# A change to a kernel

A Trainium2 kernel in Tile. Each change is traced through the code before it is run; then its result is given, and at the end why.

## The inputs

From the reference program:

~~~python
kernel_name = 'mk_macaron_d1_jaxref_r4_b155b3'
~~~

The reference program's inputs, by name, type and shape:

~~~text
L0_attn_x: float32 [4, 2048, 256]
L0_attn_Wq: float32 [256, 256]
L0_attn_Wk: float32 [256, 256]
L0_attn_Wv: float32 [256, 256]
L0_attn_Wr: float32 [256, 64]
L0_attn_Wo: float32 [256, 256]
L0_ffn_gate_w: float32 [8, 256]
L0_ffn_w1: float32 [8, 256, 256]
L0_ffn_w2: float32 [8, 256, 256]
~~~

## The kernel

This version passes the check below. Parts that the changes do not touch are left out, as marked.

~~~python
import math
from contextlib import ExitStack
import numpy as np
import concourse.bass as bass
import concourse.tile as tile
from concourse import mybir
from concourse._compat import with_exitstack
F32 = mybir.dt.float32
BF16 = mybir.dt.bfloat16
U32 = mybir.dt.uint32
AF = mybir.ActivationFunctionType
ALU = mybir.AluOpType
# ... lines 13 to 15 left out
P = 128
E = 256
H, D, K = 16, 16, 4
HG = 4
NG = H // HG
NF = D // 2
NX, FF = 8, 256
# ... lines 23 to 25 left out
GW = 3 * HG * D + HG * K
# ... lines 27 to 31 left out
C_ID, C_TRI, C_BLK, C_LT, C_CAUSAL, C_ROW, C_COL, C_ROPE = 0, 128, 256, 384, 512, 640, 768, 769
# ... lines 33 to 50 left out
        self.engine, self.clock, self.fixed, self.column = engine, clock, fixed, column
        self.end = 0.0
    def add(self, cost):
        self.end = max(self.end, self.clock.now) + cost
# ... lines 55 to 64 left out
        self.now = 0.0
# ... lines 66 to 80 left out
):
    nc = tc.nc
    N = x.shape[0]
    S = N // B
    NT = N // P
    TB = S // P
    NI = S // 512
    TPR = NT // 16
    CAP = math.ceil(N / NX)
    ST = CAP // P
    cpool = ctx.enter_context(tc.tile_pool(name="const", bufs=1))
    dpool = ctx.enter_context(tc.tile_pool(name="dram", bufs=1, space=DRAM))
    cst = cpool.tile([P, C_END], F32, name="cst")
    nc.sync.dma_start(out=cst, in_=consts)
    ident = cst[:, C_ID:C_TRI]
    tri = cst[:, C_TRI:C_BLK]
# ... lines 97 to 104 left out
    ones = cpool.tile([P, P], F32, name="ones")
    nc.vector.memset(ones, 1.0)
    eps = cpool.tile([P, 1], F32, name="eps")
# ... lines 108 to 112 left out
    normed = dpool.tile([N + CAP, E], F32, name="normed")
    x_1 = dpool.tile([N + CAP, E], F32, name="x_1")
    x_2 = [dpool.tile([S, E], F32, name=f"x_2_{b}") for b in range(B)]
    def rows(ap, t, n):
        return ap[t * P : (t + n) * P, :].rearrange("(t p) d -> p t d", p=P)
    def bcast(ap, shape):
        return ap.to_broadcast(shape)
    def experts(source, dst, base):
        GQ = min(4, ST)
        CH = 16
# ... lines 123 to 126 left out
        ) as psum:
            def bank(tag, shape=[P, 512]):
                return psum.tile(shape, F32, name=f"ps_{tag}", tag=tag, bufs=2)
            w1 = pool.tile([P, 2, NX * FF], F32, name="w1")
            w2 = pool.tile([P, 2, NX, E], F32, name="w2")
            wg = pool.tile([P, 2, NX], F32, name="wg")
            nc.scalar.dma_start(out=wg, in_=w_gate.rearrange("(c p) e -> p c e", p=P))
            logits = psum.tile(full, F32, name="logits")
            prob = pool.tile(full, F32, name="prob")
            parts = [pool.tile(full, BF16, name=f"part_{i}") for i in range(3)]
            by_row = pool.tile([P, TPR, 16, NX], F32, name="by_row")
            def begin(t):
                xs = pool.tile([P, 4, E], F32, name="xs", tag="xs", bufs=5)
                nc.sync.dma_start(out=xs, in_=source(t, 4))
                stats = pool.tile([P, 4, 6], F32, name="stats", tag="stats", bufs=2)
                mv = pool.tile([P, 4, 2], F32, name="mv", tag="mv", bufs=3)
                for i in range(4):
                    nc.vector.bn_stats(out=stats[:, i, :], in_=xs[:, i, :])
                    nc.vector.bn_aggr(out=mv[:, i, :], in_=stats[:, i, :])
                rstd = pool.tile([P, 4], F32, name="rstd", tag="rstd", bufs=3)
                nc.scalar.activation(rstd, mv[:, :, 1], AF.Sqrt, bias=eps)
                return xs, mv, rstd
            def finish(t, xs, mv, rstd):
# ... lines 150 to 154 left out
                xn = pool.tile([P, 4, E], F32, name="xn", tag="xn", bufs=4)
                xnT = pool.tile([P, 2, 512], F32, name="xnT", tag="xnT", bufs=2)
                for j in range(4):
                    if j % 2:
                        nc.gpsimd.tensor_scalar(
                            xn[:, j, :], xs[:, j, :], rstd[:, j : j + 1], shift[:, j : j + 1],
                            ALU.mult, ALU.add,
                        )
                    else:
                        nc.scalar.activation(
                            xn[:, j, :], xs[:, j, :], AF.Identity,
                            bias=shift[:, j : j + 1], scale=rstd[:, j : j + 1],
                        )
                nc.sync.dma_start(out=rows(normed, t, 4), in_=xn)
                for i in range(0, 4, 2):
                    ps = bank("t", [P, 2, 2 * P])
                    for j in range(2):
                        for c in range(2):
                            nc.tensor.transpose(
                                ps[:, c, j * P : (j + 1) * P],
                                xn[:, i + j, c * P : (c + 1) * P], ident,
                            )
                    nc.scalar.copy(xnT[:, :, i * P : (i + 2) * P], ps)
                ps = bank("h")
# ... lines 179 to 190 left out
            def rank(c):
                some = [P, CH, NX]
                pc = prob[:, c : c + CH, :]
                one = pool.tile([P, CH], F32, name="one", tag="one", bufs=2)
                nc.vector.tensor_reduce(one, logits[:, c : c + CH, :], AX.X, ALU.max)
                nc.vector.tensor_tensor(
                    pc, logits[:, c : c + CH, :], bcast(one.unsqueeze(2), some), ALU.subtract
                )
                nc.scalar.activation(pc, pc, AF.Exp)
                nc.vector.tensor_reduce(one, pc, AX.X, ALU.add)
                nc.vector.reciprocal(one, one)
                nc.vector.tensor_tensor(pc, pc, bcast(one.unsqueeze(2), some), ALU.mult)
                ahead = pool.tile([P, CH, NX, NX], F32, name="ahead", tag="ahead", bufs=2)
                held = pool.tile([P, CH, NX, NX], F32, name="held", tag="held", bufs=2)
                for e in range(NX):
                    nc.vector.tensor_tensor(
                        ahead[:, :, 0 : e + 1, e], bcast(pc[:, :, e : e + 1], [P, CH, e + 1]),
                        pc[:, :, 0 : e + 1], ALU.is_gt,
                    )
                    if e + 1 < NX:
                        nc.vector.tensor_tensor(
                            ahead[:, :, e + 1 : NX, e],
                            bcast(pc[:, :, e : e + 1], [P, CH, NX - e - 1]),
                            pc[:, :, e + 1 : NX], ALU.is_ge,
                        )
                nc.gpsimd.tensor_tensor(
                    held, ahead, bcast(pc.unsqueeze(2), [P, CH, NX, NX]), ALU.mult
                )
                place = pool.tile(some, F32, name="place", tag="place", bufs=2)
                nc.vector.tensor_reduce(place, ahead, AX.X, ALU.add)
                rest = pool.tile(some, F32, name="rest", tag="rest", bufs=2)
                nc.gpsimd.tensor_scalar(rest, pc, 0.5, 0.0, ALU.mult, ALU.add)
                for i in range(3):
                    part = parts[i][:, c : c + CH, :]
                    nc.gpsimd.tensor_copy(part, rest)
                    if i < 2:
                        nc.gpsimd.tensor_tensor(rest, rest, part, ALU.subtract)
                sel = pool.tile(some, F32, name="sel", tag="sel", bufs=2)
                nc.vector.tensor_reduce(sel, held, AX.X, ALU.add)
# ... lines 230 to 234 left out
                nc.vector.tensor_tensor(
                    by_row[:, :, c // TPR : (c + CH) // TPR, :].rearrange("p g r e -> p r g e"),
# ... lines 237 to 239 left out
            begun, flat = begin(0), None
            for t in range(0, NT, 4):
                now, begun = begun, begin(t + 4) if t + 4 < NT else None
                flat_t = finish(t, *now)
                if flat is not None:
                    spread(*flat)
                flat = flat_t
                if t and t % CH == 0:
                    rank(t - CH)
            spread(*flat)
            rank(NT - CH)
            nc.scalar.dma_start(out=w1, in_=w_1.rearrange("(c p) f -> p c f", p=P))
            nc.scalar.dma_start(out=w2, in_=w_2.rearrange("(c p) e d -> p c e d", p=P))
            if base is not None:
                zero = pool.tile([P, ST, E], F32, name="zero")
                nc.gpsimd.memset(zero, 0.0)
                for to in (normed, x_1, out):
                    nc.scalar.dma_start(
                        out=to[N : N + CAP, :].rearrange("(t p) d -> p t d", p=P), in_=zero
                    )
                for t in range(0, NT, 8):
                    nc.sync.dma_start(out=dst[t * P : (t + 8) * P, :], in_=base(t, 8))
            W = TPR * P
            ranked = pool.tile([P, W], F32, name="ranked")
            ps = bank("h")
            for g in range(TPR):
                nc.tensor.transpose(
                    ps[:, g * P : (g + 1) * P], by_row[:, g].rearrange("p r e -> p (r e)"), ident
                )
            nc.vector.tensor_copy(ranked, ps[:, 0:W])
# ... lines 270 to 272 left out
            for i in range(14):
# ... lines 274 to 289 left out
                nxt = pool.tile([P, 1], F32, name="least", tag="least", bufs=2)
# ... lines 291 to 294 left out
            kept = pool.tile([P, W], F32, name="kept")
# ... lines 296 to 304 left out
            room = pool.tile([P, 1], F32, name="room")
# ... lines 306 to 309 left out
            slot = pool.tile([P, W], F32, name="slot")
# ... lines 311 to 356 left out
                    at = pool.tile([P, CH, P], BF16, name="at", tag="at", bufs=3)
# ... lines 358 to 403 left out
            def turn(n):
                if n >= len(groups):
                    return
                xT = pool.tile([P, 2, GQ * P], F32, name="xT", tag="xT", bufs=2)
                xg = taken.pop(n)
                for i in range(0, GQ, 2):
                    ps = bank("t", [P, 2, 2 * P])
                    for j in range(2):
                        for c in range(2):
                            nc.tensor.transpose(
                                ps[:, c, j * P : (j + 1) * P], xg[i + j][:, c * P : (c + 1) * P], ident
                            )
                    nc.scalar.copy(xT[:, :, i * P : (i + 2) * P], ps)
                taken[n] = xT
            def hidden(n):
                if n >= len(groups):
                    return
                e, _ = groups[n]
# ... lines 422 to 451 left out
            def add(e, at, y, where):
                inst = nc.gpsimd.indirect_dma_start(
# ... lines 454 to 460 left out
                if mine and not final:
                    tc.declare_no_dep(
                        inst, group=f"{dst_name}_{e}", reason="rows of one expert are distinct"
                    )
                others = mine if final else added.get(e - 1, []) if not mine else []
                for o in others:
                    tc.add_manual_dep(
# ... lines 468 to 481 left out
            for n, (e, g) in enumerate(groups):
# ... lines 483 to 485 left out
                turn(n + 1)
                output(n)
                hidden(n + 1)
                for _ in range(-(-7 * GQ // ST)):
                    more()
    def attention():
        pool = actx.enter_context(tc.tile_pool(name="att", bufs=1))
        ps_rg = actx.enter_context(tc.tile_pool(name="ps_rg", bufs=1, space=PSUM))
# ... lines 494 to 501 stand in the diff
        for s in (slot_q, slot_k, slot_m):
            nc.gpsimd.memset(s, 0.0)
        nc.gpsimd.memset(slot_k[:, :, :, 0:1], 1.0)
# ... lines 505 to 513 stand in the diff
        clock = Clock()
        vec = Metered(nc.vector, clock, 0.08, 1.2e-3)
        act = Metered(nc.scalar, clock, 0.18, 0.8e-3)
        gps = Metered(nc.gpsimd, clock, 0.15, 1.95e-3)
        seqs = {}
        outs = {}
        BANKS = {"sc": 2, "mx": 3}
        turn_of = ["sc", "mx", "mx", "sc", "mx"]
        gaps = {"steps": False, "free": True}
        def bank(name, tag="mx"):
            if not gaps["steps"]:
# ... lines 525 to 617 stand in the diff
            yield
            act.activation(n3, n3, AF.Exp)
            yield
            vec.tensor_reduce(one, n3, AX.X, ALU.add)
            vec.reciprocal(one, one)
# ... lines 623 to 651 stand in the diff
            yield
            vec.tensor_tensor(over, base, pos, ALU.is_gt)
            yield
            vec.tensor_tensor(base, base, over, ALU.subtract)
# ... lines 656 to 668 stand in the diff
                    ang, bcast(base_q, wide), bcast(inv_f.unsqueeze(1), wide), ALU.mult
                )
                angles.append((ang, turn))
                yield
            for ang, turn in angles:
                act.activation(turn, ang, AF.Identity, bias=rounding, scale=0.5 / math.pi)
                yield
            for ang, turn in angles:
# ... lines 677 to 680 left out
                vec.scalar_tensor_tensor(ang, turn, -TWO_PI_LO, ang, ALU.mult, ALU.add)
# ... lines 682 to 684 left out
            for ang, turn in angles:
                act.activation(turn, ang, AF.Abs)
                yield
            yield "bank"
# ... lines 689 to 715 stand in the diff
                for weight, eng, tag in ((node_q, gps, "n"), (over_q, vec, "o")):
                    prod = pool.tile(wide, F32, name="prod", tag=f"prod_{tag}", bufs=2)
                    eng.tensor_tensor(prod, trig, bcast(weight, wide), ALU.mult)
                    got.append((prod, eng))
                yield
                for prod, eng in got:
                    four = prod.rearrange("p (h k) f -> p h (k f)", k=K)
# ... lines 723 to 726 left out
                    one = pool.tile(thin, F32, name="got", tag=f"got{len(sums)}", bufs=2)
# ... lines 728 to 738 left out
            gps.tensor_tensor(a, a, d, ALU.subtract)
            gps.tensor_tensor(a, a, c_p, ALU.add)
            vec.tensor_tensor(e, e, f, ALU.add)
            yield
# ... lines 743 to 749 stand in the diff
                to = slot[:, :, :, 1 : D + 1].rearrange("p t h (a f) -> p (t h) a f", a=2)
                eng.tensor_tensor(t[:, :, 0, :], z[:, :, 1, :], e, ALU.mult)
                yield
                eng.tensor_tensor(t[:, :, 1, :], z[:, :, 0, :], e, ALU.mult)
                yield
                eng.tensor_tensor(z, z, bcast(a.unsqueeze(2), both), ALU.mult)
                yield
                eng.tensor_tensor(to[:, :, 0, :], z[:, :, 0, :], t[:, :, 0, :], ALU.subtract)
# ... lines 758 to 761 left out
            for s, slot, tag in ((0, slot_q, "qT"), (1, slot_k, "kT")):
                yield "bank"
                ps = bank("ps_t")
                for i in range(4):
                    nc.tensor.transpose(
                        ps[:, i * P : (i + 1) * P],
                        slot[:, i].rearrange("p h w -> p (h w)"), ident,
                    )
# ... lines 770 to 778 stand in the diff
            shape = [P, 4 * HG, K, D]
            gps.tensor_tensor(
                vn.rearrange("p t h (k d) -> p (t h) k d", k=K),
                bcast(u["v"][:, t : t + 4].rearrange("p t h d -> p (t h) d").unsqueeze(2), shape),
                bcast(
                    u["share"][:, t : t + 4].rearrange("p t h k -> p (t h) k").unsqueeze(3), shape
                ),
                ALU.mult,
            )
            u["vn"].append(vn)
            yield
        def pieces(ib, at):
            if at == "two":
                return [(4 * ib + 1, P, 3 * P, 0), (4 * ib + 3, 3 * P, P, 3 * P)]
            if at == "one":
                return [(4 * ib + 2, 2 * P, 2 * P, 0)]
            return [(at, 0, 512, 0)]
# ... lines 796 to 801 left out
        def blocks(t, of):
# ... lines 803 to 852 left out
        def maximum(u, ib, ats, pair):
            q = u["qT"][ib]
            parts = []
# ... lines 856 to 899 left out
        def normalise(u, ib, of):
            nq = u["node"][:, 4 * ib : 4 * ib + 4]
            for n, t in ((2, of[2]), (0, of[0]), (1, of[1])):
# ... lines 903 to 934 left out
                one = pool.tile([P, 8, D], F32, name="sum_n", tag="sum_n", bufs=2)
# ... lines 936 to 950 left out
        def project(b, ib):
            o = outs.pop((b, ib))
            xs = pool.tile([P, 4, E], F32, name="xs_o", tag="xs_o")
            nc.sync.dma_start(out=xs, in_=rows(x_1, b * TB + 4 * ib, 4))
            for t in range(0, 4, 2):
# ... lines 956 to 967 left out
                for j in range(2):
                    for c in range(2):
                        nc.tensor.matmul(
                            ps[:, j, :], lhsT=oc[:, j, c, :], rhs=wo[:, c, :],
                            start=c == 0, stop=c == 1,
                        )
                vec.tensor_tensor(xs[:, t : t + 2, :], ps, xs[:, t : t + 2, :], ALU.add)
            nc.sync.dma_start(out=rows(x_2[b], 4 * ib, 4), in_=xs)
# ... lines 976 to 982 stand in the diff
            wide = list(range(4 * ib))
            for narrow in ("two", "one"):
                turns[ib] += wide[: 2 * ib] + [narrow]
                wide = wide[2 * ib :]
        steps = [(u, ib, at) for u in units for ib in range(NI) for at in turns[ib]]
        def maxima(ib):
# ... lines 989 to 992 left out
            order = [o for at, w in zip(heavy, (0, 2)) for o in ((at, wide[w]), (wide[w], at))]
# ... lines 994 to 1000 left out
        for pair in range(2):
            for u, ib, _ in left[pair]:
                to_do[id(u), ib] = to_do.get((id(u), ib), 0) + 1
        first, urgent, behind = [], [], []
        held = []
        wants = {}
        cost = {}
        known = {}
        engines = (vec, act, gps)
# ... lines 1010 to 1026 left out
        def advance(queue, force=False, at=0):
            while len(queue) > at:
                gen = queue[at]
                want = wants.get(id(gen))
                if at and want == "alone" or not force and not fits(gen):
                    return None
                if want == "bank":
                    if not (gaps["free"] or force):
                        return None
                    gaps["free"] = False
                    clock.now += SIDE
                step, ends = known.get(id(gen), (0, [0.0] * 3))
                was = [(e.end, max(e.end, clock.now)) for e in engines]
                try:
                    wants[id(gen)] = next(gen)
                    cost.setdefault(
                        (gen.__name__, step),
                        [e.end - b if e.end > a else 0.0 for e, (a, b) in zip(engines, was)],
                    )
                    known[id(gen)] = step + 1, [
                        e.end if e.end > a else x for e, (a, _), x in zip(engines, was, ends)
                    ]
                    return True
                except StopIteration:
                    wants.pop(id(gen), None)
                    known.pop(id(gen), None)
                    queue.pop(at)
            return False
        def take(pair, width=512):
# ... lines 1056 to 1062 stand in the diff
            at = max(fit or block, key=lambda at: columns(at[0]))
            left[pair].pop(block.index(at))
            if ib not in u["top"]:
                u["top"][ib] = pool.tile([P, 4, HG, NI], F32, name="top", tag="top", bufs=4)
            maximum(u, ib, at, pair)
            to_do[id(u), ib] -= 1
            if not to_do[id(u), ib]:
                first.append(negated(u, ib))
        def ask(u, ib):
            while ib not in u["asked"]:
                if to_do[id(u), ib]:
                    for pair in range(2):
                        if left[pair] and left[pair][0][:2] == (u, ib):
# ... lines 1076 to 1123 stand in the diff
                if n == 0:
# ... lines 1125 to 1136 stand in the diff
                for pair in range(2):
                    gaps["free"] = True
                    clock.now = max(clock.now, vec.end - LAG, act.end - LAG)
                    clock.now += 1.07 * width / 512
                    if nxt is not None:
                        made = scores(*nxt, pair)
                    take(1 - pair, width)
                    if u is units[0] and ib > 0 and n % 2 and pair:
# ... lines 1145 to 1161 left out
                    else:
                        if last:
                            act.copy(got[1], acc[1])
                            act.copy(got[2], den)
                            if u["g"] == 0:
                                outs[u["b"], ib] = pool.tile([P, 4, E], F32, name="o", tag="o", bufs=5)
                            held.append((id(u), ib))
# ... lines 1169 to 1183 stand in the diff
            gaps["free"] = True
            while advance(urgent, True):
                pass
        with tc.manual_schedule():
            run()
    experts(lambda t, n: rows(x, t, n), x_1, lambda t, n: x[t * P : (t + n) * P, :])
# ... lines 1190 to 1192 left out
def build(nc, B, S, arrays):
    args = [
        nc.dram_tensor(n, a.shape, mybir.dt.from_np(a.dtype), kind="ExternalInput").ap()
# ... lines 1196 to 1198 left out
    args.append(nc.dram_tensor("out", (n, E), F32, kind="ExternalOutput").ap())
# ... lines 1200 to 1217 left out
def kernel(**inputs):
    import concourse.bacc as bacc
    from concourse.bass_utils import run_bass_kernel_spmd
    B, S, _ = inputs["L0_attn_x"].shape
# ... lines 1222 to 1226 left out
~~~

## The check

Each version is built for the chip and then run in the instruction-level simulator with its race detector on. The run must end, and the outputs must be finite and agree with the reference within bounds. A version can fail by a data race, a semaphore race, a deadlock, NaN or inf, wrong values, a read of memory that it has not written, or a refusal by the build. The simulator fills memory that was never written with NaN and refuses most reads of bytes that still belong to an earlier tile. Tile gives a tile its slot at its first write; tiles of one tag take their slots in the order in which the code first writes them, while other ready work may be reordered; a deadlock over slots is found when the kernel is built.

## Change 1, to the kernel above

~~~diff
--- before.py
+++ after.py
@@ -494,8 +494,6 @@
         ps_ac = actx.enter_context(tc.tile_pool(name="ps_ac", bufs=1, space=PSUM))
         wa = pool.tile([P, 2, NG, GW], F32, name="wa")
         wo = pool.tile([P, 2, E], F32, name="wo")
-        nc.scalar.dma_start(out=wa, in_=w_att.rearrange("(c p) g w -> p c g w", p=P))
-        nc.scalar.dma_start(out=wo, in_=w_o.rearrange("(c p) d -> p c d", p=P))
         slot_q = pool.tile([P, 4, HG, 32], F32, name="slot_q")
         slot_k = pool.tile([P, 4, HG, 32], F32, name="slot_k")
         slot_m = pool.tile([P, 4, HG, 32], F32, name="slot_m")
@@ -505,9 +503,10 @@
         edge = pool.tile([P, 512], F32, name="edge")
         nc.gpsimd.memset(edge[:, 0 : 3 * P], 0.0)
         nc.gpsimd.tensor_copy(edge[:, 3 * P :], causal)
-        anew = pool.tile([P, HG * K, TB], F32, name="anew")
-        nc.gpsimd.memset(anew, 1.0)
-        nc.gpsimd.memset(anew[:, :, 0:1], 0.0)
+        anew = {n: pool.tile([P, HG * K, n], F32, name=f"anew_{n}") for n in (TB // 2, TB)}
+        for a in anew.values():
+            nc.gpsimd.memset(a, 1.0)
+            nc.gpsimd.memset(a[:, :, 0:1], 0.0)
         acc = [ps_ac.tile([P, 512], F32, name=f"acc_{p}") for p in range(2)]
         den = ps_ac.tile([P, 512], F32, name="den")
         nc.vector.memset(den, 0.0)
@@ -525,93 +524,98 @@
                 tag = turn_of.pop(0)
                 turn_of.append(tag)
             return ps_rg.tile([P, 512], F32, name=name, tag=tag, bufs=BANKS[tag])
+        def read(b, t):
+            xs = pool.tile([P, 2, E], F32, name="xs", tag="xs", bufs=2)
+            nc.sync.dma_start(out=xs, in_=rows(x_1, b * TB + t, 2))
+            return xs
+        def moments(b):
+            stats = pool.tile([P, TB, 6], F32, name="stats", tag="stats")
+            mv = pool.tile([P, TB, 2], F32, name="mv", tag="mv")
+            rstd = pool.tile([P, TB], F32, name="rstd", tag="rstd")
+            return stats, mv, rstd
+        def measured(xs, t, stats, mv):
+            for j in range(2):
+                vec.bn_stats(out=stats[:, t + j, :], in_=xs[:, j, :])
+                vec.bn_aggr(out=mv[:, t + j, :], in_=stats[:, t + j, :])
+                yield
+        def deviations(tr, mv, rstd):
+            act.activation(rstd[:, tr], mv[:, tr, 1], AF.Sqrt, bias=eps)
+            yield
+            vec.reciprocal(rstd[:, tr], rstd[:, tr])
+            vec.scalar_tensor_tensor(
+                mv[:, tr, 1], mv[:, tr, 0], -1.0, rstd[:, tr], ALU.mult, ALU.mult
+            )
+            yield
+        def normalised(xs, t, mv, rstd):
+            xn = pool.tile([P, 2, E], F32, name="xn", tag="xn", bufs=2)
+            for j in range(2):
+                act.activation(
+                    xn[:, j, :], xs[:, j, :], AF.Identity,
+                    bias=mv[:, t + j, 1:2], scale=rstd[:, t + j : t + j + 1],
+                )
+            return xn
+        def turn_rows(xnT, t, xn):
+            ps = bank("ps_t").rearrange("p (c n) -> p c n", c=2)
+            for j in range(2):
+                for c in range(2):
+                    nc.tensor.transpose(
+                        ps[:, c, j * P : (j + 1) * P], xn[:, j, c * P : (c + 1) * P], ident
+                    )
+            act.copy(xnT[:, :, t * P : (t + 2) * P], ps)
         def layer_norm(b):
             xnT = pool.tile([P, 2, S], F32, name="xnT", tag="xnT")
             seqs[b] = xnT
-            stats = pool.tile([P, TB, 6], F32, name="stats", tag="stats")
-            mv = pool.tile([P, TB, 2], F32, name="mv", tag="mv")
-            rstd = pool.tile([P, TB], F32, name="rstd", tag="rstd")
-            def read(t):
-                xs = pool.tile([P, 2, E], F32, name="xs", tag="xs", bufs=2)
-                nc.sync.dma_start(out=xs, in_=rows(x_1, b * TB + t, 2))
-                return xs
-            nxt = read(0)
-            yield
-            yield
-            for t in range(TB):
-                if t % 2 == 0:
-                    xs, nxt = nxt, read((t + 2) % TB)
-                vec.bn_stats(out=stats[:, t, :], in_=xs[:, t % 2, :])
-                vec.bn_aggr(out=mv[:, t, :], in_=stats[:, t, :])
-                yield
-            act.activation(rstd, mv[:, :, 1], AF.Sqrt, bias=eps)
-            yield
-            vec.reciprocal(rstd, rstd)
-            vec.scalar_tensor_tensor(
-                mv[:, :, 1], mv[:, :, 0], -1.0, rstd, ALU.mult, ALU.mult
-            )
-            yield
+            stats, mv, rstd = moments(b)
+            nxt = read(b, 0)
+            yield
+            yield
+            for t in range(0, TB, 2):
+                xs, nxt = nxt, read(b, (t + 2) % TB)
+                yield from measured(xs, t, stats, mv)
+            yield from deviations(slice(0, TB), mv, rstd)
             made = []
-            def turn():
-                t, xn = made.pop(0)
-                ps = bank("ps_t").rearrange("p (c n) -> p c n", c=2)
-                for j in range(2):
-                    for c in range(2):
-                        nc.tensor.transpose(
-                            ps[:, c, j * P : (j + 1) * P], xn[:, j, c * P : (c + 1) * P], ident
-                        )
-                act.copy(xnT[:, :, t * P : (t + 2) * P], ps)
             for t in range(0, TB, 2):
-                xs, nxt = nxt, read(t + 2) if t + 2 < TB else None
-                xn = pool.tile([P, 2, E], F32, name="xn", tag="xn", bufs=2)
-                for j in range(2):
-                    act.activation(
-                        xn[:, j, :], xs[:, j, :], AF.Identity,
-                        bias=mv[:, t + j, 1:2], scale=rstd[:, t + j : t + j + 1],
-                    )
-                made.append((t, xn))
+                xs, nxt = nxt, read(b, t + 2) if t + 2 < TB else None
+                made.append((t, normalised(xs, t, mv, rstd)))
                 if len(made) > 1:
                     yield "bank"
-                    turn()
+                    turn_rows(xnT, *made.pop(0))
                 else:
                     yield
             yield "bank"
-            turn()
-            yield "normed"
-        def prepare(b, g, u):
-            if g == 0:
-                yield from layer_norm(b)
-            xnT = seqs[b]
-            w = HG * D
-            qk = pool.tile([P, 2, TB, w], F32, name="qk", tag="qk")
-            v = pool.tile([P, TB, HG, D], F32, name="v", tag="v", bufs=2)
-            after_0 = pool.tile([P, TB + 1, HG, K], F32, name="node", tag="node", bufs=3)
-            gps.memset(after_0[:, 0], 0.0)
-            node = after_0[:, 1:]
-            share = pool.tile([P, TB, HG, K], F32, name="share", tag="share", bufs=3)
-            def project_in(name, t, cols):
-                n = cols.stop - cols.start
-                ps = bank(name)[:, 0 : 4 * n].rearrange("p (t w) -> p t w", t=4)
-                for j in range(4):
-                    for c in range(2):
-                        nc.tensor.matmul(
-                            ps[:, j, :], lhsT=xnT[:, c, (t + j) * P : (t + j + 1) * P],
-                            rhs=wa[:, c, g, cols], start=c == 0, stop=c == 1,
-                        )
-                return ps
-            for t in range(0, TB, 4):
-                yield "bank"
-                ps = project_in("ps_a", t, slice(2 * w, GW))
-                act.copy(
-                    v[:, t : t + 4].rearrange("p t h d -> p t (h d)"), ps[:, :, 0:w]
-                )
-                act.copy(
-                    node[:, t : t + 4].rearrange("p t h k -> p t (h k)"), ps[:, :, w:]
-                )
-            yield
-            n3 = node.rearrange("p t h k -> p (t h) k")
-            s3 = [P, TB * HG, K]
-            one = pool.tile([P, TB * HG], F32, name="one", tag="one")
+            turn_rows(xnT, *made.pop(0))
+            yield
+        W2 = HG * D
+        def room(u):
+            u["xnT"] = seqs[u["b"]]
+            u["qk"] = pool.tile([P, 2, TB, W2], F32, name="qk", tag="qk")
+            u["v"] = pool.tile([P, TB, HG, D], F32, name="v", tag="v", bufs=2)
+            u["after_0"] = pool.tile([P, TB + 1, HG, K], F32, name="node", tag="node", bufs=3)
+            gps.memset(u["after_0"][:, 0], 0.0)
+            u["node"] = u["after_0"][:, 1:]
+            u["flat"] = u["node"].rearrange("p t h k -> p t (h k)")
+            u["share"] = pool.tile([P, TB, HG, K], F32, name="share", tag="share", bufs=3)
+            u["part"] = pool.tile([P, HG * K, TB], F32, name="part", tag="part")
+            for n in ("pos", "base", "over"):
+                u[n] = pool.tile([P, TB, HG * K], F32, name=n, tag=n)
+        def project_in(u, name, t, cols):
+            n = cols.stop - cols.start
+            ps = bank(name)[:, 0 : 4 * n].rearrange("p (t w) -> p t w", t=4)
+            for j in range(4):
+                for c in range(2):
+                    nc.tensor.matmul(
+                        ps[:, j, :], lhsT=u["xnT"][:, c, (t + j) * P : (t + j + 1) * P],
+                        rhs=wa[:, c, u["g"], cols], start=c == 0, stop=c == 1,
+                    )
+            return ps
+        def values(u, t):
+            ps = project_in(u, "ps_a", t, slice(2 * W2, GW))
+            act.copy(u["v"][:, t : t + 4].rearrange("p t h d -> p t (h d)"), ps[:, :, 0:W2])
+            act.copy(u["flat"][:, t : t + 4], ps[:, :, W2:])
+        def probabilities(u, t, n):
+            n3 = u["node"][:, t : t + n].rearrange("p t h k -> p (t h) k")
+            s3 = [P, n * HG, K]
+            one = pool.tile([P, TB * HG], F32, name="one", tag="one")[:, 0 : n * HG]
             vec.tensor_reduce(one, n3, AX.X, ALU.max)
             yield
             vec.tensor_tensor(n3, n3, bcast(one.unsqueeze(2), s3), ALU.subtract)
@@ -623,29 +627,40 @@
             yield
             vec.tensor_tensor(n3, n3, bcast(one.unsqueeze(2), s3), ALU.mult)
             yield
-            gps.tensor_scalar(share, node, 1e-8, 1.0, ALU.add, ALU.mult)
-            u["v"], u["share"], u["node"] = v, share, node
-            yield
+            gps.tensor_scalar(
+                u["share"][:, t : t + n], u["node"][:, t : t + n], 1e-8, 1.0, ALU.add, ALU.mult
+            )
+            yield
+        def positions(u, t, n):
             yield "bank"
-            flat = node.rearrange("p t h k -> p t (h k)")
-            ps = bank("ps_n")[:, 0 : 2 * TB * HG * K].rearrange("p (s n) -> p s n", s=2)
-            within = ps[:, 1].rearrange("p (t w) -> p t w", t=TB)
+            flat = u["flat"]
+            tr = slice(t, t + n)
+            ps = bank("ps_n")[:, 0 : 2 * n * HG * K].rearrange("p (s n) -> p s n", s=2)
+            within = ps[:, 1].rearrange("p (t w) -> p t w", t=n)
             nc.tensor.matmul(
-                ps[:, 0].rearrange("p (w t) -> p w t", t=TB), lhsT=ones,
-                rhs=after_0[:, 0:TB].rearrange("p t h k -> p (h k) t"), start=True, stop=True,
+                ps[:, 0].rearrange("p (w t) -> p w t", t=n), lhsT=ones,
+                rhs=u["after_0"][:, tr].rearrange("p t h k -> p (h k) t"), start=True, stop=True,
             )
-            nc.tensor.matmul(within, lhsT=tri, rhs=flat, start=True, stop=True)
-            part = pool.tile([P, HG * K, TB], F32, name="part", tag="part")
+            nc.tensor.matmul(within, lhsT=tri, rhs=flat[:, tr], start=True, stop=True)
+            part = u["part"][:, :, tr]
+            if n == TB:
+                run = u["part"]
+            else:
+                run = pool.tile([P, HG * K, n], F32, name="run", tag="run")
             vec.tensor_tensor_scan(
-                part.rearrange("p w t -> p (w t)"), anew.rearrange("p w t -> p (w t)"),
+                run.rearrange("p w t -> p (w t)"), anew[n].rearrange("p w t -> p (w t)"),
                 ps[:, 0], 0.0, ALU.mult, ALU.add,
             )
-            pos = pool.tile([P, TB, HG * K], F32, name="pos", tag="pos")
+            if n < TB and t == 0:
+                vec.tensor_copy(part, run)
+            elif n < TB:
+                vec.tensor_tensor(
+                    part, run, bcast(u["part"][:, :, t - 1 : t], [P, HG * K, n]), ALU.add
+                )
+            pos, base, over = (u[k][:, tr] for k in ("pos", "base", "over"))
             vec.tensor_tensor(pos, within, part.rearrange("p w t -> p t w"), ALU.add)
             yield
             vec.tensor_scalar(pos, pos, 0.0, MAX_POS, ALU.max, ALU.min)
-            base = pool.tile([P, TB, HG * K], F32, name="base", tag="base")
-            over = pool.tile([P, TB, HG * K], F32, name="over", tag="over")
             yield
             vec.tensor_scalar(base, pos, ROUND, None, ALU.add)
             vec.tensor_scalar(base, base, ROUND, None, ALU.subtract)
@@ -656,13 +671,13 @@
             yield
             vec.tensor_tensor(over, pos, base, ALU.subtract)
             yield
-            vec.tensor_tensor(over, over, flat, ALU.mult)
-            yield
+            vec.tensor_tensor(over, over, flat[:, tr], ALU.mult)
+            yield
+        def turning(u, ts):
             wide = [P, 4 * HG * K, NF]
-            quarters = [slice(t, t + 4) for t in range(0, TB, 4)]
             angles = []
-            for tr in quarters:
-                base_q = base[:, tr, :].rearrange("p t c -> p (t c)").unsqueeze(2)
+            for t in ts:
+                base_q = u["base"][:, t : t + 4].rearrange("p t c -> p (t c)").unsqueeze(2)
                 ang = pool.tile(wide, F32, name="ang", tag="ang", bufs=4)
                 turn = pool.tile(wide, F32, name="turn", tag="turn", bufs=4)
                 gps.tensor_tensor(
@@ -689,27 +704,79 @@
             for ang, turn in angles:
                 act.activation(ang, ang, AF.Sin)
                 act.activation(turn, turn, AF.Sin, bias=half_pi, scale=-1.0)
+            for t in ts:
+                clock.now += 1.7
+                ps = project_in(u, "ps_q", t, slice(0, 2 * W2))
+                vec.tensor_copy(
+                    u["qk"][:, :, t : t + 4, :].rearrange("p s t w -> p t s w"),
+                    ps.rearrange("p t (s w) -> p t s w", s=2),
+                )
+            yield
+            for t, trigs in zip(ts, angles):
+                u["parts"][t // 4] = quarter(u, t // 4, *trigs)
+        def prepare(u):
+            if u["g"] == 0:
+                yield from layer_norm(u["b"])
+            room(u)
             for t in range(0, TB, 4):
-                clock.now += 1.7
-                ps = project_in("ps_q", t, slice(0, 2 * w))
-                vec.tensor_copy(
-                    qk[:, :, t : t + 4, :].rearrange("p s t w -> p t s w"),
-                    ps.rearrange("p t (s w) -> p t s w", s=2),
-                )
-            yield
-            u["rest"] = [
-                quarter(u, n, qk, flat[:, tr, :], over[:, tr, :], *trigs)
-                for n, (tr, trigs) in enumerate(zip(quarters, angles))
-            ]
-        def quarter(u, n, qk, node, over, sn, cs):
+                yield "bank"
+                values(u, t)
+            yield
+            yield from probabilities(u, 0, TB)
+            u["shared"] = True
+            yield from positions(u, 0, TB)
+            yield from turning(u, range(0, TB, 4))
+        def opening(u, h, kept):
+            half = TB // 2
+            t, tr = half * h, range(half * h, half * h + half, 2)
+            if h == 0:
+                seqs[0] = pool.tile([P, 2, S], F32, name="xnT", tag="xnT")
+                kept += moments(0)
+                room(u)
+            stats, mv, rstd = kept
+            nxt = read(0, t)
+            if h == 0:
+                of_group = w_att.rearrange("(c p) g w -> p c g w", p=P)
+                for g in range(NG):
+                    nc.scalar.dma_start(out=wa[:, :, g, :], in_=of_group[:, :, g, :])
+                nc.scalar.dma_start(out=wo, in_=w_o.rearrange("(c p) d -> p c d", p=P))
+            yield
+            for i in tr:
+                xs, nxt = nxt, read(0, i + 2 if i + 2 < t + half else t)
+                yield from measured(xs, i, stats, mv)
+            yield from deviations(slice(t, t + half), mv, rstd)
+            made = []
+            for i in tr:
+                xs, nxt = nxt, read(0, i + 2) if i + 2 < t + half else None
+                made.append((i, normalised(xs, i, mv, rstd)))
+                if len(made) > 1:
+                    yield "bank"
+                    turn_rows(u["xnT"], *made.pop(0))
+                else:
+                    yield
+            yield "bank"
+            turn_rows(u["xnT"], *made.pop(0))
+            for i in range(t, t + half, 4):
+                yield "bank"
+                values(u, i)
+            yield
+            yield from probabilities(u, t, half)
+            for i in range(t, t + half, 4):
+                yield from weighted(u, i)
+                u["queued"] += 1
+            yield from positions(u, t, half)
+            yield from turning(u, range(t, t + half, 4))
+        def quarter(u, n, sn, cs):
             n2 = 4 * HG
             wide = [P, n2 * K, NF]
             thin = [P, n2, NF]
             both = [P, n2, 2, NF]
             cos_b = bcast(cos_1.unsqueeze(1), thin)
             sin_b = bcast(sin_1.unsqueeze(1), thin)
-            node_q = node.rearrange("p t c -> p (t c)").unsqueeze(2)
-            over_q = over.rearrange("p t c -> p (t c)").unsqueeze(2)
+            node_q, over_q = (
+                u[k][:, 4 * n : 4 * n + 4].rearrange("p t c -> p (t c)").unsqueeze(2)
+                for k in ("flat", "over")
+            )
             sums = []
             for trig in (cs, sn):
                 got = []
@@ -743,7 +810,7 @@
             vec.tensor_tensor(e, e, s_p, ALU.add)
             yield
             def turned(s, slot, eng):
-                z = qk[:, s, 4 * n : 4 * n + 4, :].rearrange(
+                z = u["qk"][:, s, 4 * n : 4 * n + 4, :].rearrange(
                     "p t (h a f) -> p (t h) a f", a=2, f=NF
                 )
                 t = pool.tile(both, F32, name="turned", tag=f"turned{s}")
@@ -770,9 +837,9 @@
                 dst = pool.tile([P, 512], F32, name=tag, tag=tag, bufs=8 if s else 7)
                 act.copy(dst, ps)
                 u[tag].append(dst)
+            u["blocks"] = n + 1
             yield
             if n == NI - 1:
-                yield from weighted(u, 0)
                 u["ready"] = True
         def weighted(u, t):
             vn = pool.tile([P, 4, HG, K * D], F32, name="vn", tag="vn", bufs=5)
@@ -976,7 +1043,8 @@
             nc.sync.dma_start(out=rows(out, b * TB + 4 * ib, 4), in_=xs)
         def unit(b, g):
             return {"b": b, "g": g, "qT": [], "kT": [], "ex": {}, "asked": set(), "top": {},
-                    "vn": [], "ready": False}
+                    "vn": [], "blocks": 0, "ready": False, "parts": {},
+                    "shared": False, "queued": 0}
         units = [unit(b, g) for b in range(B) for g in range(NG)]
         turns = {ib: [4 * ib] for ib in range(NI)}
         for ib in range(NI):
@@ -1056,7 +1124,7 @@
             if not left[pair]:
                 return
             u, ib = left[pair][0][:2]
-            if not u["ready"]:
+            if u["blocks"] <= ib:
                 return
             block = [o[2] for o in left[pair] if o[0] is u and o[1] == ib]
             fit = [at for at in block if columns(at[0]) <= width]
@@ -1076,48 +1144,59 @@
                             take(pair)
                 else:
                     advance(first, True)
-        took = {True: 0, False: 0}
-        for at in prepare(units[0]["b"], units[0]["g"], units[0]):
-            took[True] += 1
-            took[False] = 0 if at == "normed" else took[False] + 1
-        for part in units[0]["rest"]:
-            for _ in part:
-                took[True] += 1
-                took[False] += 1
+        ROOM, LAG, SEEN = 1.5, 0.0, 0.25
+        span = 2 * len(steps) // len(units)
+        STEPS = {True: 126, False: 97}
         due = []
         begun = 1
-        ROOM, LAG, SEEN = 1.5, 0.0, 0.25
-        span = 2 * len(steps) // len(units)
         def begin(phase):
             nonlocal begun
             if begun < len(units):
                 w = units[begun]
-                behind.append(prepare(w["b"], w["g"], w))
-                due.append([phase, took[w["g"] == 0], w])
+                behind.append(prepare(w))
+                due.append([phase, STEPS[w["g"] == 0], w])
                 begun += 1
         def onward(force=False):
             w = due[0]
             took = advance(behind, force)
-            if "rest" in w[2] and not any(g.__name__ == "quarter" for g in behind):
-                behind[0:0] = w[2].pop("rest")
-            if not took and [g.__name__ for g in behind[:2]] == ["quarter"] * 2:
-                took = advance(behind, False, 1)
+            if w[2]["parts"] and (
+                w[2] is units[0] or not any(g.__name__ == "quarter" for g in behind)
+            ):
+                at = sum(g.__name__ == "quarter" for g in behind)
+                behind[at:at] = w[2]["parts"].values()
+                w[2]["parts"] = {}
+            for at in range(1, 3):
+                kinds = {g.__name__ for g in behind[:at]}
+                if not took and kinds == {"quarter"} and len(behind) > at and (
+                    behind[at].__name__ == "quarter" or behind[at].__name__ == "opening"
+                ):
+                    took = advance(behind, False, at)
             w[1] -= took is True
             if w[2]["ready"]:
                 due.pop(0)
             return took
         def pace(phase):
             if due:
-                for _ in range(max(1, -(-due[0][1] // max(1, due[0][0] - phase)))):
-                    if not due or not onward(phase > due[0][0]):
+                opens = due[0][2] is units[0]
+                for _ in range(8 if opens else max(1, -(-due[0][1] // max(1, due[0][0] - phase)))):
+                    if not due or not onward(not opens and phase > due[0][0]):
                         break
+        kept = []
+        behind += [opening(units[0], h, kept) for h in range(2)]
+        due.append([0, 0, units[0]])
+        while units[0]["blocks"] < 2:
+            gaps["free"] = True
+            if not onward():
+                clock.now += 0.25
         ask(units[0], 0)
         gaps["steps"] = True
+        def order(u, behind):
+            while u["shared"] and u["queued"] < min(NI, 1 + behind):
+                urgent.append(weighted(u, 4 * u["queued"]))
+                u["queued"] += 1
         def run():
             for n, (u, ib, at) in enumerate(steps):
                 if n == 0:
-                    for t in range(4, TB, 4):
-                        urgent.append(weighted(u, t))
                     begin(span // 2)
                 if ib == NI - 1 and at == turns[ib][0]:
                     begin(2 * n + span - 8)
@@ -1125,12 +1204,13 @@
                     for pair in range(2):
                         weights(scores(u, ib, at, pair), u, ib, at, pair)
                 ex = dict(u["ex"])
+                order(u, NI)
                 while len(u["vn"]) <= max(jt for jt, _, _, _ in pieces(ib, at)) // 4:
                     advance(urgent, True)
                 nxt = steps[n + 1] if n + 1 < len(steps) else None
                 width = columns(nxt[2]) if nxt is not None else 512
                 if nxt is not None and nxt[2] == turns[nxt[1]][0]:
-                    while not nxt[0]["ready"]:
+                    while nxt[0]["blocks"] <= nxt[1]:
                         onward(True)
                     ask(nxt[0], nxt[1])
                 last = at == turns[ib][-1]
@@ -1169,15 +1249,16 @@
                             urgent.append(normalise(u, ib, got))
                             if u["g"] == NG - 1:
                                 urgent.append(project(u["b"], ib))
-                    if pair == 1 and ib == NI - 1 and n + 1 < len(steps) - NI * 4:
-                        after = units[units.index(u) + 1]
-                        now = turns[ib].index(at)
-                        for t in range(4, TB, 4):
-                            if now == max(
-                                m for m, o in enumerate(turns[ib])
-                                if any(jt // 4 == t // 4 - 1 for jt, _, _, _ in pieces(ib, o))
-                            ):
-                                urgent.append(weighted(after, t))
+                    if pair == 1 and ib == NI - 1:
+                        after = units.index(u) + 1
+                        if after < len(units):
+                            order(units[after], sum(
+                                turns[ib].index(at) >= max(
+                                    m for m, o in enumerate(turns[ib])
+                                    if any(jt // 4 == b for jt, _, _, _ in pieces(ib, o))
+                                )
+                                for b in range(NI)
+                            ))
                     if not advance(first):
                         advance(urgent)
                     pace(2 * n + pair)
~~~

### Trace

1. The diff in order.
 - The `wa`/`wo` loads move into `opening`.
 - `anew` becomes a dict of [P,16,8] and [P,16,16] tiles.
 - `layer_norm` is cut into `read`, `moments`, `measured`, `deviations`, `normalised` and `turn_rows`, with tags `xs`, `stats`, `mv`, `rstd`, `xn`.
 - `prepare` is cut into `room`, `values`, `probabilities`, `positions` and `turning`. There is a new tag `run`, and `part`, `pos`, `base`, `over` are now declared in `room`.
 - `opening` is new and prepares unit 0 in two halves.
 - `quarter` reads `u["flat"]`, `u["over"]`, `u["qk"]` and sets `u["blocks"]`.
 - `weighted(u, 0)` leaves `quarter`, and `order` queues it instead.
 - `take` and the run loop gate on `blocks` instead of `ready`.
 - `onward` looks ahead over `range(1, 3)` instead of position 1 only.

2. Weights. `opening` with h=0 issues one DMA per group into `wa[:, :, g, :]`, then the `wo` load, before its first `yield`. `project_in` reads `wa` only later, through `values` and `turning`. The NG=4 slices cover the whole tile. Writers precede readers, and Tile supplies the waits.

3. Sizes. `BLK` lookups such as `4 * ib` with TB=S/128, NI=S/512 give TB=4·NI. Taking S=2048 as a trial, TB is 16. The new SBUF bytes per partition are `anew_8` 16·8·4=512 and `run` 512. This is small growth, so no total is formed.

4. Do the half-prefix sums agree with the whole scan?
 - For h=0, `tr` is 0:8 and the rhs is `after_0[:, 0:8]`, that is zero and nodes 0..6. The scan restarts at each column through `anew[8][:, :, 0:1]` = 0, and `part[:, :, 0:8]` is copied from `run`.
 - For h=1 the rhs is `after_0[:, 8:16]`, nodes 7..14, plus `part[:, :, 7]`, which holds nodes 0..6. Slot 8 becomes nodes 0..7 and slot 15 nodes 0..14, as before.
 - PSUM use is 2·8·16=256 fp32, inside one bank. The two matmuls are single groups with `start=True, stop=True`, so clearing the bits loses no partial sum, which fits the Trainium skill's PSUM page.
 - The scan has one PSUM tensor input and the addition to `pos` has one. Both are legal.

5. Statistics by halves. `deviations(slice(0, 8), ...)` reads `mv[:, 0:8]`, written by `measured` for i=0,2,4,6. h=1 covers 8..15. `kept += moments(0)` extends the shared list in place, and h=1 unpacks the same three tiles. No unwritten column is read.

6. Can h=1 start out of turn? When h=0 ends, `advance` meets StopIteration, pops, and steps h=1 once, to its first read of `xs`. h=0 has emitted all its `xs` readers by then, so two slots suffice. Next `parts` {0,1} is inserted at position 0, ahead of h=1.

7. Can `prepare(units[1])` slip in when h=1 ends at position 2? The pop lets it run one step, which is `room` and one `memset` of `node` (bufs=3), up to `yield "bank"`. `qk`, `over` and `base` get slots only at their first writes, and quarters 2 and 3 are inserted in front of it. Closed.

8. Values for unit 0. `order` skips it because `shared` stays False. `opening` runs `weighted` itself, before `turning`, so block ib's `vn` exists before `blocks` exceeds ib. The loop `while len(u["vn"]) <= ...` needs index ib at most, and `while nxt[0]["blocks"] <= nxt[1]: onward(True)` guarantees it. No endless loop.

9. `vn` for later units. With bufs=5, the current unit holds four and `1 + behind` rises as blocks 0, 1, 2, 3 meet their last use. For ib=3 the turns are [12], six wide, "two", six wide, "one", so the last uses rise with the block. Closed.

10. Lookahead depth. The old code advanced a second quarter only, position 1. The new loop runs `for at in range(1, 3)` and accepts `behind[at].__name__ == "quarter"` at position 2 as well. For units after the first, `parts` puts four quarters in the queue. Are there buffers for three at once?
 - The tags are `prod_n` and `prod_o` with bufs=2, and `got{len(sums)}` with bufs=2.
 - The `got` tiles enter `sums`. The printed combinations (`gps.tensor_tensor(a, a, d, ...)`, `vec.tensor_tensor(e, e, f, ...)`) and then `turned` read `a` and `e`. The lines binding these names are left out. If they are the `got` tiles, they live from the sums to the end of the rotation.

11. Worked case.
 - Quarter 0 has finished its sums, with reads of its `got` tiles not yet emitted; it holds one slot of `got0`.
 - Quarter 1 has finished its sums and holds the second. `advance` returns None for it when its want is "alone", which `slot_q` and `slot_k` being single tiles makes the likely place to ask for it; that line is left out.
 - If quarter 0 does not fit in this gap, `took` is None at position 0 and at position 1. Position 2 is then tried, and quarter 2 may emit its products and its `got0` write.
 - That third `got0` needs quarter 0's slot, whose remaining reader comes later in the written order on the GpSimd queue. The Trainium skill's PSUM page calls that queue strict FIFO, and the code is inside `tc.manual_schedule()`. The write waits for readers queued behind it, which is a cycle.

12. Does anything stop quarter 2? `fits` is left out. It limits by engine time, and nothing printed counts live tiles. Before the change at most two quarters could be open, matching bufs=2. Now three may be. The order of `qT` stays safe only through "alone".

13. The same depth during unit 0: positions 0 and 1 are quarters and position 2 is `opening`, whose tags `ang`/`turn` use two plus two of four slots. That use is covered.

14. Weighing. Arithmetic, halves, weights and `vn` close. The place that does not close is the third open quarter over two-slot tags. It depends on engine timing in `fits` but has many chances across the units, and it would show as a slot deadlock at build. The forecast is a deadlock, with a pass possible if `fits` or the unseen yields keep quarter 2 back.

Verdict before the run: it deadlocks (chance of passing: 42 in 100).

### Result

The version deadlocked.

~~~text
DeadlockException: Deadlock detected!
Tile xs_10403 (needed by I-10404, InstDMACopy from kernel.py::529) is waiting for a slot of tag 'xs' (without tag= or offset=, a tile's tag is its name) of pool 'att' (bufs=2); all of that tag's slots are held by xs_10330, xs_10354.
Tile got_7323 (needed by I-7324, InstTensorTensor from kernel.py::61) is waiting for a slot of tag 'got0' of pool 'att' (bufs=2); all of that tag's slots are held by got_7190, got_7216.
Tile got_7326 (needed by I-7327, InstTensorTensor from kernel.py::61) is waiting for a slot of tag 'got1' of pool 'att' (bufs=2); all of that tag's slots are held by got_7193, got_7219.
Tile mx_7358 (needed by I-7360, InstMatmult from kernel.py::935) is waiting for a slot of tag 'mx' (without tag= or offset=, a tile's tag is its name) of pool 'ps_rg' (bufs=3); all of that tag's slots are held by mx_7332, mx_7333, mx_7357.
If the tiles on a line above must be live at the same time, raise bufs= for their tag or give some of them another tag.
  line 1305, in kernel: build(nc, B, S, arrays)
  line 1281, in build: with tile.TileContext(nc) as tc:
~~~

## Trying a fix

Steps 10 to 12 found it: the message's `got_7323` is likely the third quarter's `got0`, with `got_7190` and `got_7216` holding both slots; `got_7326` repeats this on `got1`. The `xs` and `mx` lines likely follow. Position 2 must admit only `opening`.

~~~diff
--- before.py
+++ after.py
@@ -1169,4 +1169,6 @@
                 kinds = {g.__name__ for g in behind[:at]}
                 if not took and kinds == {"quarter"} and len(behind) > at and (
+                    at == 1 or behind[at] in opened
+                ) and (
                     behind[at].__name__ == "quarter" or behind[at].__name__ == "opening"
                 ):
@@ -1183,5 +1185,6 @@
                         break
         kept = []
-        behind += [opening(units[0], h, kept) for h in range(2)]
+        opened = [opening(units[0], h, kept) for h in range(2)]
+        behind += opened
         due.append([0, 0, units[0]])
         while units[0]["blocks"] < 2:
~~~

A quarter can now be advanced only from position 0 or 1, so at most two are open against two `got` slots, as before the change. The two generators of `opening` keep position 2, so unit 0 can still overlap. No tile or byte is added. The remaining risk is a second fault behind this one, in the `xs` reads, the `mx` banks or the earlier start allowed by `blocks`; none showed in the printed lines. Chance of passing: 82 in 100.

The patched version passed the check.

The run passed, and the patched version was not run on a chip. It confirms that the limits on position 2 remove the deadlock. It does not show which unit stalled; that `xs` and `mx` only followed stays likely. The patch cures the fault: at most two quarters are open, so the bound no longer rests on `fits`. It gives up the overlap of a third quarter, and `opening` keeps position 2.

## Why change 1 failed

The rule that decides is the message's own: a tile waits while all slots of its tag are held, and `bufs=` must cover the tiles that are live together. A quarter takes its `got` tiles from tags with `bufs=2`, so two quarters may hold them across yields.

Before the change, `onward` advanced a second quarter only at position 1, through `advance(behind, False, 1)`. That cap protected the two slots whatever the engine timing said.

The build stops while the instructions are being ordered, so no program exists and nothing reaches a chip.

The trace in hindsight. Steps 10 to 12 decided it: a third open quarter over two-slot tags. The cycle of step 11 fits the message but is not printed in it.

One false phrase, without effect: step 3 writes "`BLK` lookups such as `4 * ib`"; no `BLK` lookup stands there, only the constant `C_BLK`.

Step 13 covers only `opening` at position 2. Once that generator ends, unit 0's quarters 2 and 3 follow quarters 0 and 1, if those are still open, so a third quarter was possible there too; the patched version bars it with the same condition.

Steps 10 to 12 leaned on left-out lines: `fits`, the "alone" yield, and the binding of `a` and `e`. The message, with the passing run, bears out that `fits` did not hold the third quarter back and that two quarters' `got` tiles were still live.

To carry over. When a change deepens how many generators of one kind may be interleaved, compare the new number that can be open with `bufs` of every tag they hold across yields, and look for a cap that does not depend on engine timing.
